# A change to a kernel

A Trainium2 kernel in raw Bass. Each change is traced through the code before it is run; then its result is given, and at the end why.

## The kernel

This version passes the check below. Parts that the changes do not touch are left out, as marked.

~~~python
from contextlib import ExitStack
import numpy as np
import concourse.bass as bass
from concourse import mybir
F32 = mybir.dt.float32
F32R = mybir.dt.float32r
BF16 = mybir.dt.bfloat16
ALU = mybir.AluOpType
ACT = mybir.ActivationFunctionType
AX = mybir.AxisListType
P = 128
BATCH, SEQ = 2, 1024
TOK = BATCH * SEQ
TILES = TOK // P
BLK = 512
BLKS = TOK // BLK
HEADS, DH, SEG, PM = 16, 64, 64, 16
PAIRS = HEADS // 2
KEYS = SEG + PM
ITER = 256
# ... lines 21 to 28 left out
CONVPAD = 6
# ... lines 30 to 34 left out
def alloc(nc, ctx):
    def sb(name, shape, dt=F32):
        return ctx.enter_context(nc.sbuf_tensor(name, shape, dt))
    def ps(name, shape, dt=F32):
        return ctx.enter_context(nc.psum_tensor(name, shape, dt))
    def sem(name):
        return ctx.enter_context(nc.semaphore(name))
    return sb, ps, sem
def stage_modulation(nc, d, g):
    with ExitStack() as ctx:
        sb, ps, sem = alloc(nc, ctx)
        ct = sb("ct", [P, 2, BATCH])
        st = sb("st", [P, 2, BATCH])
        wmod = sb("wmod", [P, 2, 6 * P])
        mag = sb("mag", [P, 2, 2, BATCH])
        sgn = sb("sgn", [P, 2, 2, BATCH])
        mp = ps("mp", [P, 2, 6, BATCH])
        s_c, s_x, s_silu, s_mod, s_dve = sem("m_c"), sem("m_x"), sem("m_silu"), sem("m_mod"), sem("m_dve")
        block = ctx.enter_context(nc.Block())
        @block.sync
        def _(sp):
            sp.dma_start(ct[:, :, :], d["ct"]).then_inc(s_c, 16)
            sp.dma_start(wmod[:, :, :], d["wmod"]).then_inc(s_c, 16)
            sp.dma_start(g.X[:, :], d["xT"]).then_inc(s_x, 16)
# ... lines 59 to 69 left out
        def _(pe):
            pe.wait_ge(s_silu, 1)
            for layer in range(2):
                for v in range(6):
                    mm = nc.tensor.matmul(mp[:, layer, v, :], wmod[:, layer, v * P:(v + 1) * P],
                                          st[:, layer, :], start=True, stop=True)
            mm.then_inc(s_mod, 1)
        @block.vector
        def _(dve):
# ... lines 79 to 85 left out
            for n, v in enumerate((1, 4)):
                nc.vector.tensor_scalar(g.mod[:, :, v, :], g.mod[:, :, v, :], 1.0, None, ALU.add).then_inc(s_dve, 1)
# ... lines 88 to 92 left out
            nc.vector.tensor_scalar(sgn[:, :, :, :], sgn[:, :, :, :], -1.0, None, ALU.add).then_inc(s_dve, 1)
            dve.wait_ge(s_dve, 11)
            nc.vector.tensor_scalar(mag[:, :, :, :], mag[:, :, :, :], 0.25, None, ALU.max).then_inc(s_dve, 1)
            dve.wait_ge(s_dve, 12)
            nc.vector.tensor_tensor(gates, mag[:, :, :, :], sgn[:, :, :, :], ALU.mult).then_inc(s_dve, 1)
def stage_norm(nc, g, tag, layer, half, rms=None, residual=None, loads=(), splits=()):
    norms = 2 if rms else 1
    scale, shift = (1, 0) if half == 0 else (4, 3)
    with ExitStack() as ctx:
        sb, ps, sem = alloc(nc, ctx)
        D, XN, SQ = (sb(tag + n, [P, TOK]) for n in ("D", "XN", "SQ"))
        ST, R = sb(tag + "ST", [P, norms, TILES]), sb(tag + "R", [P, norms, TILES])
        RH, RL = (sb(tag + n, [P, norms, TILES], F32R) for n in ("RH", "RL"))
# ... lines 106 to 119 stand in the diff
        def cols(b):
            return slice(b * BLK, (b + 1) * BLK)
        @block.sync
        def _(sp):
            for dst, src in loads:
                sp.dma_start(dst, src).then_inc(s_load, 16)
            if loads:
                sp.wait_ge(s_load, 16 * len(loads))
        @block.tensor
        def _(pe):
            def mean_square(n, b):
                i = ORDER.index((n, b))
                pe.wait_ge(s_sq, i + 1)
                if i >= 2:
                    pe.wait_ge(s_root, i - 1)
                for t in range(TB):
                    at = slice(b * BLK + t * P, b * BLK + (t + 1) * P)
                    mm = nc.tensor.matmul(ms_ps[:, i % 2, t:t + 1], SQ[:, at], g.mean_col[:, :], start=True, stop=True)
# ... lines 138 to 154 stand in the diff
                if b >= 2:
                    broadcast(0, b - 2)
            for i in range(3, len(ORDER)):
                mean_square(*ORDER[i])
                broadcast(*ORDER[i - 1])
            broadcast(*ORDER[-1])
        @block.scalar
        def _(act):
            nc.scalar.preload_act_table(ACT.Sqrt)
            def root(n, b):
                i = ORDER.index((n, b))
                act.wait_ge(s_ms, i + 1)
                nc.scalar.activation(ST[:, n, TB * b:TB * (b + 1)], ms_ps[:, i % 2, 0:TB], ACT.Sqrt,
# ... lines 168 to 174 stand in the diff
            done = 0
            for i, (n, b) in enumerate(ORDER):
                if n == 0:
                    act.wait_ge(s_cent, b + 1)
                    nc.scalar.activation(SQ[:, cols(b)], d_ps[:, b % 2, :], ACT.Square).then_inc(s_sq, 1)
                else:
                    modulate(b)
                    done += 1
                    act.wait_ge(s_h, b + 1)
                    act.wait_ge(s_ms, ORDER.index((0, b)) + 1)
                    nc.scalar.activation(SQ[:, cols(b)], g.H[:, cols(b)], ACT.Square).then_inc(s_sq, 1)
                if i >= 1:
                    root(*ORDER[i - 1])
                if 4 <= i < 4 + len(splits):
                    if i == 4:
                        act.wait_ge(s_load, 16 * len(loads))
                    raw, high, _ = splits[i - 4]
                    nc.scalar.activation(high, raw, ACT.Copy).then_inc(s_high, 1)
            root(*ORDER[-1])
            for b in range(done, BLKS):
                modulate(b)
        @block.gpsimd
        def _(pool):
            for i, (n, b) in enumerate(ORDER):
                pool.wait_ge(s_inv, 4 * i + 3)
                if i >= 2:
                    pool.wait_ge(s_r, i - 1)
# ... lines 202 to 206 left out
        def _(dve):
            def inverse(n, b):
                i, tiles = ORDER.index((n, b)), slice(TB * b, TB * (b + 1))
                dve.wait_ge(s_root, i + 1)
                nc.vector.reciprocal(R[:, n, tiles], ST[:, n, tiles]).then_inc(s_inv, 1)
                dve.wait_ge(s_inv, 4 * i + 1)
                nc.vector.tensor_copy(RH[:, n, tiles], R[:, n, tiles]).then_inc(s_inv, 1)
                dve.wait_ge(s_inv, 4 * i + 2)
                nc.vector.tensor_tensor(RL[:, n, tiles], R[:, n, tiles], RH[:, n, tiles], ALU.subtract).then_inc(s_inv, 1)
                if i >= 2:
                    dve.wait_ge(s_r, i - 1)
                nc.vector.tensor_tensor(DH[:, i % 2, :].rearrange("p (t k) -> p t k", t=TB),
                                        g.ident[:, :].unsqueeze(1).broadcast_to([P, TB, P]),
                                        RH[:, n, tiles].unsqueeze(2).broadcast_to([P, TB, P]), ALU.mult).then_inc(s_inv, 1)
            def apply(n, b):
# ... lines 222 to 233 stand in the diff
                        for c in range(BLKS):
# ... lines 235 to 241 stand in the diff
                    inverse(*ORDER[i - 1])
                if i >= 2:
                    apply(*ORDER[i - 2])
                if 5 <= i < 5 + len(splits):
                    raw, high, low = splits[i - 5]
                    dve.wait_ge(s_high, i - 4)
                    nc.vector.tensor_tensor(low, raw, high, ALU.subtract)
            inverse(*ORDER[-1])
            for n, b in ORDER[-2:]:
                apply(n, b)
NEIGHBOUR = [i ^ 1 for i in range(32)]
def attention_loads(d, g, sb):
# ... lines 254 to 261 left out
    loads = [(g.Y[:, :], d["wqk"]), (a.wv[:, :], d["wv"]), (a.wo[:, :, :], d["wo"]),
             (a.pmk[:, :, :], d["pmk"]), (a.maskb[:, :], d["maskb"]), (a.identb[:, :], d["identb"])]
    for par in range(2):
        for seg in range(SEGS):
            loads.append((a.V[SEG:KEYS, par, seg, :], d["pmv"]))
    wqk = g.Y[:, :].rearrange("p (a b) -> p a b", b=P)
    halves = [slice(0, PAIRS), slice(PAIRS, 2 * PAIRS)]
    splits = [(a.wv[:, :], a.wvh[:, :], a.wvl[:, :])] + [(wqk[:, h, :], a.wqkh[:, h, :], a.wqkl[:, h, :]) for h in halves]
    return a, loads, splits
def stage_attention(nc, d, g, a):
    with ExitStack() as ctx:
        sb, ps, sem = alloc(nc, ctx)
# ... lines 274 to 276 left out
        T = sb("T", [P, 2, 2, ITER])
# ... lines 278 to 283 left out
        PR = sb("PR", [P, 4, QG, KEYS])
        PT = sb("PT", [KEYS, 4, QG, P])
        OT = sb("OT", [P, 2, PAIRS, ITER])
# ... lines 287 to 291 left out
        s_pm, s_gh, s_gl, s_cs = (sem("a_" + n) for n in ("pm", "gh", "gl", "cs"))
        s_qk, s_rot, s_sin, s_add = (sem("a_" + n) for n in ("qk", "rot", "sin", "add"))
        s_v, s_vev = sem("a_v"), sem("a_vev")
        s_sc, s_mx, s_nm, s_exp, s_sum, s_rc, s_pr = (sem("a_" + n) for n in ("sc", "mx", "nm", "exp", "sum", "rc", "pr"))
        s_tr, s_ptev, s_av, s_oev, s_y, s_yev = (sem("a_" + n) for n in ("tr", "ptev", "av", "oev", "y", "yev"))
# ... lines 297 to 311 left out
        def _(sp):
            def load(n, par):
                src = d["cs"][bass.ds(n, 1), :, :].rearrange("o p n -> (o p) n")
# ... lines 315 to 324 left out
        def _(pe):
            def scores(it, par, u):
# ... lines 327 to 332 left out
                for j in range(QG):
                    for s in range(2):
                        mm = nc.tensor.matmul(
# ... lines 336 to 339 left out
                mm.then_inc(s_sc, 1)
            def transposes(U, u):
# ... lines 342 to 344 left out
                for j in range(QG):
                    mm = nc.tensor.transpose(pt_bank[0:KEYS, u % 2, j, :], PR[:, u % 4, j, :], g.ident[:, :])
                mm.then_inc(s_tr, 1)
            def values(U, u, it, par):
# ... lines 349 to 354 left out
                for j in range(QG):
                    for s in range(2):
                        for odd in range(2):
                            head = 2 * (QG * hh + j) + odd
                            mm = nc.tensor.matmul(o_bank[DH * odd:DH * (odd + 1), j, SEG * s:SEG * (s + 1)],
                                                  V[:, par, 2 * sp_ + s, head * DH:(head + 1) * DH],
                                                  PT[:, (u - 1 + odd) % 4, j, SEG * s:SEG * (s + 1)], start=True, stop=True)
                mm.then_inc(s_av, 1)
            def project_qk(n, par, i):
                if not (isinstance(n, int) and n == 0 and i < 2):
                    pe.wait_ge(s_rot, 2 * (n * ROPES + i - 1))
                for h in range(2):
# ... lines 367 to 369 left out
                    mm = nc.tensor.matmul(out, wqkl[:, c, :], Gh[:, par, :], start=False, stop=True)
                mm.then_inc(s_qk, 1)
# ... lines 372 to 378 left out
            def project_out(it, par, vdone):
                pe.wait_ge(s_oev, (it + 1) * (UNITS // 2))
                pe.wait_ge(s_vev, vdone)
                for hp in range(PAIRS):
                    mm = nc.tensor.matmul(v_bank[:, 0:ITER], wo[:, hp, :], OT[:, par, hp, :],
                                          start=(hp == 0), stop=(hp == PAIRS - 1))
                mm.then_inc(s_y, 1)
# ... lines 386 to 426 left out
        def _(dve):
            def low_block(n, par):
# ... lines 429 to 431 left out
                nc.vector.tensor_tensor(Gl[:, par, :], g.U[:, bass.ds(n * ITER, ITER)], Gh[:, par, :], ALU.subtract).then_inc(s_gl, 1)
# ... lines 433 to 442 left out
            def softmax_a(it, u):
# ... lines 444 to 446 left out
                nc.vector.tensor_reduce(MX[:, u % 2, :], S, AX.X, ALU.max).then_inc(s_mx, 1)
# ... lines 448 to 451 left out
            def softmax_b(it, u):
                U = it * UNITS + u
                dve.wait_ge(s_exp, U + 1)
                nc.vector.tensor_reduce(SM[:, u % 2, :], PR[:, u % 4, :, :], AX.X, ALU.add).then_inc(s_sum, 1)
# ... lines 456 to 481 left out
        def _(pool):
# ... lines 483 to 489 left out
            def add(n, par, i):
# ... lines 491 to 494 left out
                if i % 4 < 2:
                    nc.gpsimd.tensor_tensor(Q[:, par, two, :], T[:, i % 2, :, :], S[:, i % 2, :, :], ALU.add).then_inc(s_add, 1)
                else:
                    nc.gpsimd.tensor_tensor(K[:, par, two, :, 0:SEG], T[:, i % 2, :, :].rearrange("p h (s k) -> p h s k", s=SEGS),
                                            S[:, i % 2, :, :].rearrange("p h (s k) -> p h s k", s=SEGS), ALU.add).then_inc(s_add, 1)
# ... lines 500 to 512 left out
        def _(act):
# ... lines 514 to 523 left out
            def take_pt(U, u, it):
# ... lines 525 to 527 left out
                nc.scalar.activation(PT[:, u % 4, :, :], pt_bank[0:KEYS, u % 2, :, :], ACT.Copy).then_inc(s_ptev, 1)
            def take_v(n, par, v):
# ... lines 530 to 532 left out
                for s in range(2):
                    nc.scalar.activation(V[0:SEG, par, 2 * (v // 2) + s, 512 * (v % 2):512 * (v % 2 + 1)],
                                         v_bank[SEG * s:SEG * (s + 1), :], ACT.Copy).then_inc(s_vev, 1)
            def take_o(U, u, it, par):
# ... lines 537 to 539 left out
                nc.scalar.activation(OT[:, par, QG * hh:QG * (hh + 1), P * sp_:P * (sp_ + 1)], o_bank[:, :, :],
                                     ACT.Copy).then_inc(s_oev, 1)
            def take_y(it):
                act.wait_ge(s_y, it + 3)
                nc.scalar.activation(g.Y[:, bass.ds(it * ITER, ITER)], v_bank[:, 0:ITER], ACT.Copy).then_inc(s_yev, 1)
            def high_block(n, par):
                if not (isinstance(n, int) and n < 2):
                    act.wait_ge(s_v, (n - 1) * (VH // 2))
                nc.scalar.activation(Gh[:, par, :], g.U[:, bass.ds(n * ITER, ITER)], ACT.Copy).then_inc(s_gh, 1)
# ... lines 549 to 579 left out
def stage_route(nc, d, g, r, e):
    with ExitStack() as ctx:
        sb, ps, sem = alloc(nc, ctx)
# ... lines 583 to 591 left out
        SP = sb("SP", [P, TILES, 2, EXPERTS])
        lg = ps("lg", [P, 2, TILES // 2, EXPERTS])
        rt = ps("rt", [P, 2, 4, P])
        s_lg, s_sig, s_v, s_tr, s_ev, s_hh = (sem("r_" + n) for n in ("lg", "sig", "v", "tr", "ev", "hh"))
# ... lines 596 to 601 left out
        def _(pe):
            for t in range(TILES):
                mm = nc.tensor.matmul(lg[:, t // 8, t % 8, :], g.H[:, t * P:(t + 1) * P], gate[:, :], start=True, stop=True)
                if t % 8 == 7:
                    mm.then_inc(s_lg, 1)
            pe.wait_ge(s_v, ROUTE_STEPS)
            for q in range(TILES // 4):
                if q >= 2:
                    pe.wait_ge(s_ev, q - 1)
                for t in range(4):
                    mm = nc.tensor.transpose(rt[:, q % 2, t, :], SP[:, 4 * q + t, :, :], g.ident[:, :])
                mm.then_inc(s_tr, 1)
        @block.gpsimd
        def _(pool):
# ... lines 616 to 619 left out
            for n in range(AHEAD):
                pool.wait_ge(e.s_wh, n + 1)
                nc.gpsimd.tensor_tensor(e.WL[:, n, :, :], e.W[:, n, 0:3, :], e.WH[:, n, 0:3, :], ALU.subtract).then_inc(e.s_wl, 1)
        @block.scalar
        def _(act):
# ... lines 625 to 628 left out
            for b in range(BLKS):
                cols = slice(b * BLK, (b + 1) * BLK)
                nc.scalar.activation(g.Hh[:, cols], g.H[:, cols], ACT.Copy).then_inc(s_hh, 1)
            for n in range(AHEAD):
                act.wait_ge(e.s_ld[n], 16)
                nc.scalar.activation(e.WH[:, n, :, :], e.W[:, n, :, :], ACT.Copy).then_inc(e.s_wh, 1)
            for q in range(TILES // 4):
                act.wait_ge(s_tr, q + 1)
                nc.scalar.activation(g.RT[:, q * BLK:(q + 1) * BLK].rearrange("p (t k) -> p t k", t=4),
                                     rt[:, q % 2, :, :], ACT.Copy).then_inc(s_ev, 1)
        @block.vector
        def _(dve):
# ... lines 641 to 660 left out
            step(nc.vector.scalar_tensor_tensor(out=LOW[:, :, :], in0=EQ[:, :, :], scalar=-BIG, in1=SF[:, :, :],
                                                op0=ALU.mult, op1=ALU.add))
            step(nc.vector.tensor_reduce(per_group(M2), grouped(LOW), AX.X, ALU.max))
            step(nc.vector.tensor_scalar(CNT[:, :, :], CNT[:, :, :], 2.0, -BIG, ALU.is_lt, ALU.mult))
            step(nc.vector.tensor_tensor(CNT[:, :, :], CNT[:, :, :], M1[:, :, :], ALU.add))
            step(nc.vector.tensor_tensor(M2[:, :, :], M2[:, :, :], CNT[:, :, :], ALU.max))
            step(nc.vector.tensor_tensor(GA[:, :, 0:GROUPS], M1[:, :, :], M2[:, :, :], ALU.add))
# ... lines 668 to 673 left out
            step(nc.vector.tensor_scalar(LOW[:, :, :], LOW[:, :, :], 0.0, None, ALU.add))
# ... lines 675 to 680 left out
            step(nc.vector.tensor_reduce(WS[:, :], SF[:, :, :], AX.X, ALU.add))
            step(nc.vector.tensor_scalar(WS[:, :], WS[:, :], 1e-20, None, ALU.add))
# ... lines 683 to 687 left out
            step(nc.vector.tensor_tensor(SP[:, :, 1, :], SF[:, :, :], RH[:, :, :], ALU.subtract))
            assert n == ROUTE_STEPS, n
ROUTE_STEPS = 90
def stage_experts(nc, d, g, e):
# ... lines 692 to 695 left out
    with ExitStack() as ctx:
        sb, ps, sem = alloc(nc, ctx)
        W, WH, WL = e.W, e.WH, e.WL
        zero = sb("zero", [P, BLK], BF16)
        SG, TT = (sb(n, [P, 2, BLK]) for n in ("SG", "TT"))
        HH = sb("HH", [P, 4, BLK])
        HHh, HHl = (sb(n, [P, 4, BLK], F32R) for n in ("HHh", "HHl"))
        g_ps, u_ps, rb_ps, acc = (ps(n, [P, 2, BLK]) for n in ("g_ps", "u_ps", "rb_ps", "acc"))
        s_ld, s_wh, s_wl = e.s_ld, e.s_wh, e.s_wl
        s_z, s_g, s_u, s_rb, s_silu, s_t, s_hh, s_hi, s_lo, s_down, s_out = (
            sem("e_" + n) for n in ("z", "g", "u", "rb", "silu", "t", "hh", "hi", "lo", "down", "out"))
# ... lines 707 to 719 left out
        def cols(half, tb):
            return slice((half * TBS + tb) * BLK, (half * TBS + tb + 1) * BLK)
# ... lines 722 to 727 left out
        def _(sp):
            def body(half, n, k, uses, c):
# ... lines 730 to 732 left out
                sp.dma_start(W[:, k, :, :].rearrange("p a b -> p (a b)"),
                             d["w4"][bass.ds(n - half * CHUNKS, 1), :, :].rearrange("o p n -> (o p) n")).then_inc(s_ld[k], 16)
            runs(sp, body)
        @block.gpsimd
        def _(pool):
            def body(half, n, k, uses, c):
# ... lines 739 to 741 left out
                nc.gpsimd.tensor_tensor(WL[:, k, :, :], W[:, k, 0:3, :], WH[:, k, 0:3, :], ALU.subtract).then_inc(s_wl, 1)
            runs(pool, body)
        @block.tensor
        def _(pe):
# ... lines 746 to 760 left out
            def body(half, n, k, uses, c):
                for tb in range(TBS):
# ... lines 763 to 772 left out
                    three(u_ps[:, tb, :], k, 1, hi, lo, True, True).then_inc(s_u, 1)
# ... lines 774 to 786 left out
        def _(act):
            nc.scalar.preload_act_table(ACT.Silu)
            def round_weights(n, k, uses):
# ... lines 790 to 792 left out
                nc.scalar.activation(WH[:, k, :, :], W[:, k, :, :], ACT.Copy).then_inc(s_wh, 1)
            def high(U, j):
# ... lines 795 to 797 left out
                nc.scalar.activation(HHh[:, j, :], HH[:, j, :], ACT.Copy).then_inc(s_hi, 1)
            def take_sums(half):
                act.wait_ge(s_down, (half + 1) * CHUNKS * TBS)
                for tb in range(TBS):
                    nc.scalar.activation(g.Y[:, cols(half, tb)], acc[:, tb, :], ACT.Copy).then_inc(s_out, 1)
            def body(half, n, k, uses, c):
                for tb in range(TBS):
# ... lines 805 to 809 left out
                    if not early(U, 1):
                        high(U - 1, (j - 1) % 4)
# ... lines 812 to 816 left out
            high(ALL * TBS - 1, 3)
            take_sums(1)
        @block.vector
        def _(dve):
            nc.vector.memset(zero[:, :], 0.0).then_inc(s_z, 1)
            def low(U, j):
# ... lines 823 to 825 left out
                nc.vector.tensor_tensor(HHl[:, j, :], HH[:, j, :], HHh[:, j, :], ALU.subtract).then_inc(s_lo, 1)
            def body(half, n, k, uses, c):
                for tb in range(TBS):
                    U, j = n * TBS + tb, (2 * k + tb) % 4
                    dve.wait_ge(s_silu, U + 1)
                    dve.wait_ge(s_u, U + 1)
                    nc.vector.tensor_tensor(TT[:, tb, :], SG[:, tb, :], u_ps[:, tb, :], ALU.mult).then_inc(s_t, 1)
                    if not early(U, 1):
                        low(U - 1, (j - 1) % 4)
# ... lines 835 to 841 left out
            low(ALL * TBS - 1, 3)
def stage_moe(nc, d, g, r):
    with ExitStack() as ctx:
        sb, _, _ = alloc(nc, ctx)
        g.RT = sb("RT", [P, TOK], F32R)
        g.Hh, g.Hl = sb("Hh", [P, TOK], F32R), sb("Hl", [P, TOK], F32R)
        _, _, sem = alloc(nc, ctx)
        e = Shared()
        e.W = sb("W", [P, RING, 4, P])
        e.WH, e.WL = sb("WH", [P, RING, 4, P], F32R), sb("WL", [P, RING, 3, P], F32R)
        e.s_ld = [sem(f"e_ld{k}") for k in range(RING)]
        e.s_wh, e.s_wl = sem("e_wh"), sem("e_wl")
        stage_route(nc, d, g, r, e)
        stage_experts(nc, d, g, e)
W2 = SEQ + CONVPAD
DIRS = 2
def mamba_loads(d, sb):
# ... lines 859 to 864 stand in the diff
               (m.cb[:, :, :], d["cb"]), (m.dtb[:, :], d["dtb"]), (m.al[:, :], d["alog"]), (m.tri[:, :, :], d["tri"]),
               (m.wp[:, :, :], d["wp"]), (m.op[:, :], d["opT"])]
# ... lines 867 to 881 stand in the diff
        SHIFT = (3, 0)
        FAR = (-2, 2)
        block = ctx.enter_context(nc.Block())
        def blocks(eng, body):
            with eng.Fori(0, BATCH) as b:
                with eng.Fori(0, SEQ // BLK) as h:
                    for j in range(JOBS):
                        body(b, h, j, (b * (SEQ // BLK) + h) * JOBS + j)
        @block.sync
        def _(sp):
            for b in range(BATCH):
                t0 = b * SEQ
                for dst, src in ((U2[0:HD, 0, b, 3:3 + SEQ], g.U[0:HD, t0:t0 + SEQ]),
                                 (U2[HD:P, 0, b, 4:3 + SEQ], g.U[0:HD, t0:t0 + SEQ - 1]),
                                 (U2[0:HD, 1, b, 0:SEQ], g.U[HD:P, t0:t0 + SEQ]),
                                 (U2[HD:P, 1, b, 0:SEQ - 1], g.U[HD:P, t0 + 1:t0 + SEQ])):
                    sp.dma_start(dst, src).then_inc(s_u2, 16)
        @block.gpsimd
        def _(pool):
            nc.gpsimd.memset(U2[0:HD, 0, :, 0:3], 0.0).then_inc(s_pad, 1)
            nc.gpsimd.memset(U2[HD:P, 0, :, 0:4], 0.0).then_inc(s_pad, 1)
            nc.gpsimd.memset(U2[0:HD, 1, :, SEQ:W2], 0.0).then_inc(s_pad, 1)
            nc.gpsimd.memset(U2[HD:P, 1, :, SEQ - 1:W2], 0.0).then_inc(s_pad, 1)
        @block.tensor
        def _(pe):
# ... lines 907 to 928 stand in the diff
            for k in range(2):
                for dr in range(DIRS):
                    nc.tensor.matmul(sum_ps[:, k, 2 * dr:2 * dr + 2, :], m.tri[:, 2 * dr + k, :],
                                     m.AA[:, :, 2 * dr:2 * dr + 2].rearrange("p t h -> p h t"), start=True, stop=True)
            nc.tensor.matmul(sum_ps[:, 2, :, :], g.ones[:, :], m.AA[:, :, :].rearrange("p t h -> p h t"),
                             start=True, stop=True).then_inc(s_sum, 1)
# ... lines 935 to 940 stand in the diff
            act.wait_ge(s_v, 4)
            nc.scalar.activation(LN[:, :, :], W1[:, :, :], ACT.Ln).then_inc(s_act, 1)
            nc.scalar.preload_act_table(ACT.Silu)
            def job(b, h, j, J):
                dr, c = j // 4, j % 4
                act.wait_ge(s_job, J + 1)
                at = bass.ds(b * SEQ + h * BLK, BLK)
                if c < 3:
                    nc.scalar.activation(m.XBC[:, dr, c, at], job_ps[:, j % 4, :], ACT.Silu, bias=cb[:, dr, c:c + 1]).then_inc(s_ev, 1)
                else:
                    nc.scalar.activation(m.SZ[:, dr, at], job_ps[:, j % 4, :], ACT.Silu).then_inc(s_ev, 1)
            blocks(act, job)
            act.wait_ge(s_sum, 1)
            nc.scalar.activation(m.EX[:, :, :, :], sum_ps[:, :, :, :], ACT.Exp).then_inc(s_act, 1)
        @block.vector
        def _(dve):
            n = 0
            def step(ins):
                nonlocal n
                ins.then_inc(s_v, 1)
                n += 1
                dve.wait_ge(s_v, n)
            for dr in range(DIRS):
# ... lines 964 to 969 stand in the diff
            step(nc.vector.tensor_tensor(NV[:, :, :], NV[:, :, :], VV[:, :, :], ALU.min))
            dve.wait_ge(s_act, 2)
            step(nc.vector.tensor_scalar(W1[:, :, :], E[:, :, :], 1.0, None, ALU.add))
            step(nc.vector.tensor_scalar(DD[:, :, :], W1[:, :, :], -1.0, None, ALU.add))
            step(nc.vector.tensor_scalar(IZ[:, :, :], DD[:, :, :], 0.0, None, ALU.is_equal))
            step(nc.vector.tensor_tensor(DD[:, :, :], DD[:, :, :], IZ[:, :, :], ALU.add))
            step(nc.vector.reciprocal(DD[:, :, :], DD[:, :, :]))
            dve.wait_ge(s_act, 3)
            step(nc.vector.tensor_tensor(LN[:, :, :], LN[:, :, :], IZ[:, :, :], ALU.add))
            step(nc.vector.tensor_tensor(LN[:, :, :], LN[:, :, :], E[:, :, :], ALU.mult))
            step(nc.vector.tensor_tensor(LN[:, :, :], LN[:, :, :], DD[:, :, :], ALU.mult))
            step(nc.vector.scalar_tensor_tensor(out=m.DT[:, :, :], in0=VV[:, :, :], scalar=0.0, in1=LN[:, :, :],
                                                op0=ALU.max, op1=ALU.add))
# ... lines 983 to 986 left out
def stage_mamba_scan(nc, g, m):
    SEQS, STEPS = DIRS * BATCH, SEQ // P
    with ExitStack() as ctx:
        sb, ps, sem = alloc(nc, ctx)
# ... lines 991 to 1003 left out
        (s_z, s_cp, s_ar, s_t, s_d, s_ed, s_bt, s_gm, s_dx, s_ds, s_mt, s_y, s_y1, s_y2, s_h1, s_h2, s_yt, s_yev) = (
            sem("s_" + n) for n in ("z", "cp", "ar", "t", "d", "ed", "bt", "gm", "dx", "ds", "mt", "y", "y1", "y2", "h1",
# ... lines 1006 to 1009 left out
        def tile(i, q):
            dr, b = q // BATCH, q % BATCH
            return i + b * STEPS if dr == 0 else i * -1 + (b * STEPS + STEPS - 1)
        def at(i, q, n=P):
            return bass.ds(tile(i, q) * n, n)
# ... lines 1015 to 1026 left out
        def heads(i, q, kind):
            dr = q // BATCH
            return m.EX[:, kind, 2 * dr:2 * dr + 2, bass.ds(tile(i, q), 1)].broadcast_to([P, 2, HD])
        LAST = (STEPS - 1, SEQS - 1)
        @block.scalar
        def _(act):
            nc.scalar.preload_act_table(ACT.Exp)
            def copy(i, q, U):
                if not early(U, SEQS):
                    act.wait_ge(s_y, U - (SEQS - 1))
                nc.scalar.activation(CP[:, q, :, :], m.XBC[:, q // BATCH, :, at(i, q)], ACT.Copy).then_inc(s_cp, 1)
            def body(i, q, U):
# ... lines 1039 to 1043 left out
                act.wait_ge(s_d, U + 1)
# ... lines 1045 to 1048 left out
                nc.scalar.activation(BT[:, q, :], d_ps[:, q % 2, 2, :], ACT.Copy).then_inc(s_bt, 1)
            def take_y(i, q, U):
                act.wait_ge(s_yt, U + 1)
                nc.scalar.activation(m.YB[:, q // BATCH, at(i, q)], yt_ps[:, q % 2, 0, :], ACT.Copy).then_inc(s_yev, 1)
# ... lines 1053 to 1058 left out
        def _(pool):
            def decays(i, q, U):
                dr = q // BATCH
                if not early(U):
                    pool.wait_ge(s_d, U - 1)
                shape = [P, 2, P]
                nc.gpsimd.tensor_tensor(AR[:, q % 2, :, :], m.tri[:, 2 * dr, :].unsqueeze(1).broadcast_to(shape),
                                        m.AA[:, bass.ds(tile(i, q), 1), 2 * dr:2 * dr + 2].rearrange("p o h -> p h o")
# ... lines 1067 to 1082 left out
        def _(pe):
            def phase1(i, q, U):
                dr, k = q // BATCH, q % 2
# ... lines 1086 to 1093 left out
                nc.tensor.matmul(d_ps[:, k, 0:2, :], m.tri[:, 2 * dr + 1, :], AR[:, k, :, :], start=True, stop=True)
                nc.tensor.transpose(d_ps[:, k, 2, :], CP[:, q, 1, :], g.ident[:, :]).then_inc(s_d, 1)
# ... lines 1096 to 1128 left out
        def _(dve):
            nc.vector.memset(HST[:, :, :, :], 0.0).then_inc(s_z, 1)
            def body(i, q, U):
                dr, k = q // BATCH, q % 2
                dve.wait_ge(s_t, U + 1)
                nc.vector.tensor_tensor(GM[:, k, :], t_ps[:, k, 1, :], m.tri[:, 2 * dr, :], ALU.mult).then_inc(s_gm, 1)
# ... lines 1135 to 1137 left out
                nc.vector.tensor_tensor(DX[:, k, :, :], t_ps[:, k, 0, :].rearrange("p (h c) -> p h c", h=2),
                                        m.DT[:, bass.ds(tile(i, q), 1), 2 * dr:2 * dr + 2].rearrange("p o h -> p h o")
# ... lines 1140 to 1146 left out
            def result(i, q, U):
# ... lines 1148 to 1154 left out
                nc.vector.tensor_tensor(YT[:, k, :, :], two(0), YT[:, k, :, :], ALU.add).then_inc(s_y2, 1)
                dve.wait_ge(s_h1, U + 1)
                nc.vector.tensor_tensor(HST[:, q, :, :], two(2), HD1[:, k, :, :], ALU.add).then_inc(s_h2, 1)
# ... lines 1158 to 1160 left out
def stage_mamba_output(nc, g, m):
    with ExitStack() as ctx:
        sb, ps, sem = alloc(nc, ctx)
        wp, op = m.wp, m.op
        YG = sb("YG", [P, DIRS, TOK])
        SQ = sb("oSQ", [P, 2, BLK])
        CAT = sb("CAT", [P, 2, BLK])
        ms_ps, r_ps = ps("oms", [P, 2, BLK]), ps("or", [P, 2, BLK])
        cat_ps, o_ps = ps("cat_ps", [P, 2, BLK]), ps("oo_ps", [P, 2, BLK])
        s_dl = sem("o_dl")
        s_g1, s_g2, s_sq, s_ms, s_st, s_r, s_b, s_yn, s_cat, s_cc, s_o, s_out = (
            sem("o_" + n) for n in ("g1", "g2", "sq", "ms", "st", "r", "b", "yn", "cat", "cc", "o", "out"))
# ... lines 1173 to 1176 left out
        DH, DL = sb("oDH", [P, 2, TB, P], F32R), sb("oDL", [P, 2, TB, P], F32R)
        GN, DS = (g.vec["gn_f"], g.vec["gn_b"]), (g.vec["D_f"], g.vec["D_b"])
        def cols(n):
            return slice((n // 2) * BLK, (n // 2 + 1) * BLK)
# ... lines 1181 to 1187 left out
        def _(pe):
            def mean_square(n):
# ... lines 1190 to 1192 left out
                for t in range(TB):
                    mm = nc.tensor.matmul(ms_ps[:, n % 2, t:t + 1], SQ[:, n % 2, t * P:(t + 1) * P], g.mean_col[:, :],
                                          start=True, stop=True)
                mm.then_inc(s_ms, 1)
            def broadcast(n):
                if n >= 2:
                    pe.wait_ge(s_yn, n - 1)
                pe.wait_ge(s_r, 4 * (n + 1))
                nc.tensor.matmul(r_ps[:, n % 2, :], g.onesr[:, :], DH[:, n % 2, :, :], start=True, stop=False)
                pe.wait_ge(s_dl, n + 1)
                nc.tensor.matmul(r_ps[:, n % 2, :], g.onesr[:, :], DL[:, n % 2, :, :], start=False, stop=True).then_inc(s_b, 1)
            def project(n):
                blk, dr = n // 2, n % 2
# ... lines 1206 to 1219 left out
        def _(act):
# ... lines 1221 to 1226 left out
            def root(n):
                act.wait_ge(s_ms, n + 1)
                nc.scalar.activation(ST[:, n, :], ms_ps[:, n % 2, 0:TB], ACT.Sqrt, bias=g.eps5).then_inc(s_st, 1)
            def take_cat(n):
                blk = n // 2
                if n % 2:
# ... lines 1233 to 1235 left out
                    nc.scalar.activation(CAT[:, blk % 2, :], cat_ps[:, blk % 2, :], ACT.Copy).then_inc(s_cc, 1)
            steps((square, 0), (root, 1), (take_cat, 3))
        @block.gpsimd
        def _(pool):
            def gate(n):
                dr = n % 2
                pool.wait_ge(s_g1, n + 1)
                nc.gpsimd.tensor_tensor(YG[:, dr, cols(n)], YG[:, dr, cols(n)], m.SZ[:, dr, cols(n)], ALU.mult).then_inc(s_g2, 1)
            def diagonal(n):
                pool.wait_ge(s_r, 4 * n + 3)
# ... lines 1246 to 1251 left out
        def _(dve):
            def skip(n):
                dr = n % 2
                nc.vector.scalar_tensor_tensor(out=YG[:, dr, cols(n)], in0=m.XBC[:, dr, 0, cols(n)], scalar=DS[dr],
                                               in1=m.YB[:, dr, cols(n)], op0=ALU.mult, op1=ALU.add).then_inc(s_g1, 1)
            def inverse(n):
                dve.wait_ge(s_st, n + 1)
                nc.vector.reciprocal(R[:, n, :], ST[:, n, :]).then_inc(s_r, 1)
                dve.wait_ge(s_r, 4 * n + 1)
                nc.vector.tensor_copy(RH[:, n, :], R[:, n, :]).then_inc(s_r, 1)
                dve.wait_ge(s_r, 4 * n + 2)
                nc.vector.tensor_tensor(RL[:, n, :], R[:, n, :], RH[:, n, :], ALU.subtract).then_inc(s_r, 1)
                if n >= 2:
                    dve.wait_ge(s_b, n - 1)
                nc.vector.tensor_tensor(DH[:, n % 2, :, :], g.ident[:, :].unsqueeze(1).broadcast_to([P, TB, P]),
                                        RH[:, n, :].unsqueeze(2).broadcast_to([P, TB, P]), ALU.mult).then_inc(s_r, 1)
            def normalise(n):
# ... lines 1269 to 1271 left out
                nc.vector.scalar_tensor_tensor(out=y, in0=y, scalar=GN[n % 2], in1=r_ps[:, n % 2, :],
                                               op0=ALU.mult, op1=ALU.mult).then_inc(s_yn, 1)
            def finish(n):
                blk = n // 2
                if n % 2:
                    dve.wait_ge(s_o, blk + 1)
                    nc.vector.scalar_tensor_tensor(out=g.Y[:, cols(n)], in0=o_ps[:, blk % 2, :], scalar=g.vec["op_b"],
                                                   in1=g.H[:, cols(n)], op0=ALU.add, op1=ALU.add).then_inc(s_out, 1)
            steps((skip, 0), (inverse, 2), (normalise, 3), (finish, 5))
def stage_mamba(nc, g, m):
    with ExitStack() as ctx:
        sb, _, _ = alloc(nc, ctx)
        m.XBC, m.SZ = sb("XBC", [P, DIRS, 3, TOK]), sb("SZ", [P, DIRS, TOK])
        m.DT, m.AA, m.EX = sb("DT", [P, TILES, 4]), sb("AA", [P, TILES, 4]), sb("EX", [P, 3, 4, TILES])
        stage_mamba_project(nc, g, m)
        with ExitStack() as inner:
            m.YB = inner.enter_context(nc.sbuf_tensor("YB", [P, DIRS, TOK], F32))
# ... lines 1289 to 1297 left out
def stage_ffn(nc, g, f, out):
    CH = HID1 // P
    with ExitStack() as ctx:
        sb, ps, sem = alloc(nc, ctx)
# ... lines 1302 to 1304 left out
        PA, PR = sb("PA", [P, TILES, BLOCKS16 + FTOP]), sb("fPR", [P, TILES, BLOCKS16 + FTOP])
        T8, MK = sb("fT8", [P, TILES, 8]), sb("MK", shape, BF16)
        MKT = sb("MKT", [BLOCKS16, TOK], BF16)
        HR = sb("HR", [P, CH, TOK])
        lg = ps("flg", [P, 512])
        mt_ps = ps("mt_ps", [BLOCKS16, 8, P], BF16)
        h_ps, mb_ps, y_ps = ps("fh", [P, 2, BLK]), ps("fmb", [P, 2, BLK]), ps("fy", [P, 2, BLK])
        s_lg, s_v, s_exp, s_mt, s_mev, s_h, s_hr, s_mb, s_hm, s_y, s_yb, s_x, s_out = (
            sem("f_" + n) for n in ("lg", "v", "exp", "mt", "mev", "h", "hr", "mb", "hm", "y", "yb", "x", "out"))
        JOBS = BLKS * CH
        def cols(b):
            return slice(b * BLK, (b + 1) * BLK)
        block = ctx.enter_context(nc.Block())
        @block.sync
        def _(sp):
            for b in range(BLKS):
                sp.wait_ge(s_x, b + 1)
                sp.dma_start(out[:, cols(b)], g.X[:, cols(b)]).then_inc(s_out, 16)
            sp.wait_ge(s_out, 16 * BLKS)
        @block.tensor
        def _(pe):
            for t in range(TILES):
                mm = nc.tensor.matmul(lg[:, t * BLOCKS16:(t + 1) * BLOCKS16], g.H[:, t * P:(t + 1) * P], wr[:, :],
                                      start=True, stop=True)
            mm.then_inc(s_lg, 1)
            for J in range(JOBS):
                if J >= 2:
                    pe.wait_ge(s_hr, J - 1)
                nc.tensor.matmul(h_ps[:, J % 2, :], w1[:, (J % CH) * P:(J % CH + 1) * P], g.H[:, cols(J // CH)],
                                 start=True, stop=True).then_inc(s_h, 1)
            pe.wait_ge(s_v, FFN_STEPS)
            for half in range(2):
                if half:
                    pe.wait_ge(s_mev, 1)
                for t in range(8):
                    mm = nc.tensor.transpose(mt_ps[:, t, :], MK[:, 8 * half + t, :], identb[:, :])
                mm.then_inc(s_mt, 1)
            for J in range(JOBS + 1):
# ... lines 1343 to 1348 left out
                if J >= 1:
# ... lines 1350 to 1354 left out
                    mm = nc.tensor.matmul(y_ps[:, b % 2, :], w2[:, c, :], HR[:, c, cols(b)], start=(c == 0), stop=(c == CH - 1))
                    if c == CH - 1:
                        mm.then_inc(s_y, 1)
        @block.scalar
        def _(act):
            nc.scalar.preload_act_table(ACT.Exp)
            for J in range(JOBS):
# ... lines 1362 to 1364 left out
                act.wait_ge(s_h, J + 1)
                nc.scalar.activation(HR[:, J % CH, cols(J // CH)], h_ps[:, J % 2, :], ACT.Relu,
                                     bias=b1[:, J % CH:J % CH + 1]).then_inc(s_hr, 1)
            for half in range(2):
                act.wait_ge(s_mt, half + 1)
                nc.scalar.activation(MKT[:, half * SEQ:(half + 1) * SEQ].rearrange("e (t k) -> e t k", t=8),
                                     mt_ps[:, :, :], ACT.Copy).then_inc(s_mev, 1)
            for b in range(BLKS):
                act.wait_ge(s_y, b + 1)
                nc.scalar.activation(g.Y[:, cols(b)], y_ps[:, b % 2, :], ACT.Identity, bias=g.vec["b2"]).then_inc(s_yb, 1)
        @block.vector
        def _(dve):
# ... lines 1377 to 1385 left out
            step(nc.vector.tensor_tensor(V[:, :, :], lg[:, 0:TILES * BLOCKS16].rearrange("p (t e) -> p t e", t=TILES),
                                         br[:, :].unsqueeze(1).broadcast_to(shape), ALU.add))
            step(nc.vector.tensor_reduce(MX[:, :], V[:, :, :], AX.X, ALU.max))
            step(nc.vector.tensor_tensor(V[:, :, :], V[:, :, :], over(MX), ALU.subtract))
# ... lines 1390 to 1393 left out
            step(nc.vector.tensor_reduce(SM[:, :], V[:, :, :], AX.X, ALU.add))
# ... lines 1395 to 1402 left out
            for J in range(JOBS):
                at = HR[:, J % CH, cols(J // CH)]
                dve.wait_ge(s_mb, J + 1)
                dve.wait_ge(s_hr, J + 1)
                nc.vector.tensor_tensor(at, at, mb_ps[:, J % 2, :], ALU.mult).then_inc(s_hm, 1)
            for b in range(BLKS):
                batch = b * BLK // SEQ
                dve.wait_ge(s_yb, b + 1)
                nc.vector.scalar_tensor_tensor(out=g.X[:, cols(b)], in0=g.Y[:, cols(b)],
                                               scalar=g.mod[:, 1, 5, batch:batch + 1], in1=g.X[:, cols(b)],
                                               op0=ALU.mult, op1=ALU.add).then_inc(s_x, 1)
FFN_STEPS = 43
VECS = ("g_norm", "norm_w", "op_b", "b2", "gn_f", "gn_b", "D_f", "D_b")
def program(nc, d, out):
    with ExitStack() as ctx:
        sb, _, _ = alloc(nc, ctx)
        g = Shared()
        g.X, g.H, g.U, g.Y = (sb(n, [P, TOK]) for n in ("X", "H", "U", "Y"))
        g.mod, g.vecs = sb("mod", [P, 2, 6, BATCH]), sb("vecs", [P, len(VECS)])
        g.ident, g.center, g.ones = (sb(n, [P, P]) for n in ("ident", "center", "ones"))
        g.onesr = sb("onesr", [P, P], F32R)
        g.mean_col, g.eps = sb("mean_col", [P, 1]), sb("eps", [P, 2])
        g.eps5, g.eps_machine = g.eps[:, 0:1], g.eps[:, 1:2]
        g.vec = {n: g.vecs[:, i:i + 1] for i, n in enumerate(VECS)}
        stage_modulation(nc, d, g)
        with ExitStack() as scope:
            a, loads, splits = attention_loads(d, g, alloc(nc, scope)[0])
            stage_norm(nc, g, "n0", 0, 0, rms=(g.vec["g_norm"], g.eps_machine), loads=loads, splits=splits)
            stage_attention(nc, d, g, a)
        with ExitStack() as scope:
            r, loads = route_loads(d, alloc(nc, scope)[0])
            stage_norm(nc, g, "n1", 0, 1, residual=(0, 2), loads=loads)
# ... lines 1435 to 1441 stand in the diff
            stage_norm(nc, g, "n3", 1, 1, residual=(1, 2), loads=loads)
            stage_ffn(nc, g, f, out)
def constants():
    def bits(a):
        return np.ascontiguousarray((np.ascontiguousarray(a, np.float32).view(np.uint32) >> 16).astype(np.uint16))
    inv = (1.0 / np.float32(10000.0) ** (np.arange(0, DH, 2, dtype=np.float32) / np.float32(DH))).astype(np.float32)
    ang = np.repeat(np.arange(SEQ, dtype=np.float32)[:, None] * inv, 2, axis=-1)
    sign = np.where(np.arange(DH) % 2 == 0, np.float32(-1), np.float32(1))
    cs = np.stack([np.cos(ang), np.sin(ang) * sign])
    cs = np.tile(cs.transpose(2, 1, 0), (2, BATCH, 1))
# ... lines 1452 to 1466 left out
def layouts(x, sel):
# ... lines 1468 to 1494 left out
    L["wz"] = np.stack([np.concatenate([m[:, 0:P], np.zeros((HD, P), m.dtype)]) for m in inw], 1)
    wdt = np.zeros((P, 4), np.float32)
    wdt[0:HD, 0:2], wdt[HD:P, 2:4] = inw[0][:, 4 * P:], inw[1][:, 4 * P:]
    L["wdt"] = wdt
    cw = [a[f"L1_attn_{k}_conv_w"].T for k in dirs]
    L["cw"] = np.stack([np.stack([np.repeat(m[[3 - 2 * q, 2 - 2 * q]], HD, axis=0) for q in range(2)], 1) for m in cw], 1)
    L["cb"] = np.stack([a[f"L1_attn_{k}_conv_b"].reshape(3, P).T for k in dirs], 1)
    L["dtb"] = np.broadcast_to(np.concatenate([a[f"L1_attn_{k}_dt_bias"] for k in dirs]), (P, 4))
# ... lines 1503 to 1511 left out
def kernel(**inputs):
# ... lines 1513 to 1523 left out
    return np.ascontiguousarray(r.results[0]["out_xT"].T).reshape(BATCH, SEQ, P)
~~~

## The check

Each version is built for the chip and then run in the instruction-level simulator with its race detector on. The run must end, and the outputs must be finite and agree with the reference within bounds. A version can fail by a data race, a semaphore race, a deadlock, NaN or inf, wrong values, a read of memory that it has not written, or a refusal by the build. The simulator fills memory that was never written with NaN and refuses most reads of bytes that still belong to an earlier tile.

## Change 1, to the kernel above

~~~diff
--- before.py
+++ after.py
@@ -106,14 +106,13 @@
         DH, DL = (sb(tag + n, [P, 2, BLK], F32R) for n in ("DH", "DL"))
         d_ps, ms_ps, r_ps = (ps(tag + n, [P, 2, BLK]) for n in ("d_ps", "ms_ps", "r_ps"))
         s_cent, s_d, s_sq, s_ms, s_root, s_inv = (sem(tag + n) for n in ("cent", "d", "sq", "ms", "root", "inv"))
-        s_r, s_xn, s_h = (sem(tag + n) for n in ("r", "xn", "h"))
+        s_r, s_ap, s_h = (sem(tag + n) for n in ("r", "ap", "h"))
         s_dl = sem(tag + "dl")
-        s_u = sem(tag + "u") if rms else None
-        s_res = sem(tag + "res") if residual else None
         s_load = sem(tag + "load") if loads else None
         s_high = sem(tag + "high") if splits else None
         block = ctx.enter_context(nc.Block())
         TB = BLK // P
+        RES = BLKS if residual else 0
         ORDER = [(0, b) for b in range(BLKS)]
         if rms:
             ORDER = [(0, 0), (0, 1), (0, 2), (0, 3), (1, 0), (1, 1), (1, 2), (1, 3)]
@@ -138,17 +137,17 @@
                 mm.then_inc(s_ms, 1)
             def broadcast(n, b):
                 i = ORDER.index((n, b))
-                for m, c in ORDER[max(i - 2, 0):max(i - 1, 0)]:
-                    pe.wait_ge(s_xn if m == 0 else s_u, c + 1)
+                if i >= 2:
+                    pe.wait_ge(s_ap, i - 1)
                 pe.wait_ge(s_inv, 4 * (i + 1))
                 nc.tensor.matmul(r_ps[:, i % 2, :], g.onesr[:, :], DH[:, i % 2, :], start=True, stop=False)
                 pe.wait_ge(s_dl, i + 1)
                 nc.tensor.matmul(r_ps[:, i % 2, :], g.onesr[:, :], DL[:, i % 2, :], start=False, stop=True).then_inc(s_r, 1)
             for b in range(BLKS):
                 if residual:
-                    pe.wait_ge(s_res, b + 1)
+                    pe.wait_ge(s_d, b + 1)
                 if b >= 2:
-                    pe.wait_ge(s_d, b - 1)
+                    pe.wait_ge(s_d, RES + b - 1)
                 nc.tensor.matmul(d_ps[:, b % 2, :], g.center[:, :], g.X[:, cols(b)], start=True, stop=True).then_inc(s_cent, 1)
                 if b >= 1:
                     mean_square(0, b - 1)
@@ -168,7 +167,7 @@
                                      bias=(rms[1] if n else g.eps5)).then_inc(s_root, 1)
             def modulate(b):
                 batch = b * BLK // SEQ
-                act.wait_ge(s_xn, b + 1)
+                act.wait_ge(s_ap, b + 1)
                 nc.scalar.activation(g.H[:, cols(b)], XN[:, cols(b)], ACT.Identity,
                                      scale=g.mod[:, layer, scale, batch:batch + 1],
                                      bias=g.mod[:, layer, shift, batch:batch + 1]).then_inc(s_h, 1)
@@ -222,12 +221,12 @@
                 i = ORDER.index((n, b))
                 dve.wait_ge(s_r, i + 1)
                 if n == 0:
-                    dve.wait_ge(s_d, b + 1)
-                    nc.vector.tensor_tensor(XN[:, cols(b)], D[:, cols(b)], r_ps[:, i % 2, :], ALU.mult).then_inc(s_xn, 1)
+                    dve.wait_ge(s_d, RES + b + 1)
+                    nc.vector.tensor_tensor(XN[:, cols(b)], D[:, cols(b)], r_ps[:, i % 2, :], ALU.mult).then_inc(s_ap, 1)
                 else:
                     dve.wait_ge(s_h, b + 1)
                     nc.vector.scalar_tensor_tensor(out=g.U[:, cols(b)], in0=g.H[:, cols(b)], scalar=rms[0],
-                                                   in1=r_ps[:, i % 2, :], op0=ALU.mult, op1=ALU.mult).then_inc(s_u, 1)
+                                                   in1=r_ps[:, i % 2, :], op0=ALU.mult, op1=ALU.mult).then_inc(s_ap, 1)
             for i, (n, b) in enumerate(ORDER):
                 if n == 0:
                     if residual and b == 0:
@@ -235,7 +234,7 @@
                             batch = c * BLK // SEQ
                             nc.vector.scalar_tensor_tensor(out=g.X[:, cols(c)], in0=g.Y[:, cols(c)],
                                                            scalar=g.mod[:, residual[0], residual[1], batch:batch + 1],
-                                                           in1=g.X[:, cols(c)], op0=ALU.mult, op1=ALU.add).then_inc(s_res, 1)
+                                                           in1=g.X[:, cols(c)], op0=ALU.mult, op1=ALU.add).then_inc(s_d, 1)
                     dve.wait_ge(s_sq, ORDER.index((0, b)) + 1)
                     nc.vector.tensor_copy(D[:, cols(b)], d_ps[:, b % 2, :]).then_inc(s_d, 1)
                 if i >= 1:
@@ -859,6 +858,7 @@
     m = Shared()
     m.wx, m.cw = sb("wx", [P, DIRS, 3 * P]), sb("cw", [P, DIRS, 2, 3 * P])
     m.wz, m.wdt = sb("wz", [P, DIRS, P]), sb("wdt", [P, 4])
+    m.wzh, m.wzl = (sb(n, [P, DIRS, P], F32R) for n in ("wzh", "wzl"))
     m.cb, m.dtb, m.al = sb("cb", [P, DIRS, 3]), sb("dtb", [P, 4]), sb("al", [P, 4])
     m.tri, m.wp, m.op = sb("tri", [P, 4, P]), sb("wp", [P, DIRS, HD]), sb("op", [P, P])
     return m, [(m.wx[:, :, :], d["wxbc"]), (m.cw[:, :, :, :], d["cw"]), (m.wz[:, :, :], d["wz"]), (m.wdt[:, :], d["wdt"]),
@@ -867,15 +867,18 @@
 def stage_mamba_project(nc, g, m):
     with ExitStack() as ctx:
         sb, ps, sem = alloc(nc, ctx)
-        U2 = sb("U2", [P, DIRS, BATCH, W2])
+        U2h, U2l = (sb(n, [P, DIRS, BATCH, W2], F32R) for n in ("U2h", "U2l"))
+        U2 = U2l[:, :, :, :].bitcast(F32)
+        wch, wcl = (sb(n, [P, DIRS, 2, 3 * P], F32R) for n in ("wch", "wcl"))
         wc = sb("wc", [P, DIRS, 2, 3 * P])
-        wx, cw, wz, wdt, cb, dtb, al = m.wx, m.cw, m.wz, m.wdt, m.cb, m.dtb, m.al
+        wx, cw, wdt, cb, dtb, al = m.wx, m.cw, m.wdt, m.cb, m.dtb, m.al
         A = sb("A", [P, 4])
         shape = [P, TILES, 4]
         VV, NV, E, W1, DD, IZ, LN = (sb(n, shape) for n in ("VV", "NV", "E", "W1", "DD", "IZ", "LN"))
         job_ps = ps("job_ps", [P, 4, BLK])
         dt_ps = ps("dt_ps", shape)
         sum_ps = ps("sum_ps", [P, 3, 4, TILES])
+        s_u2h, s_u2l, s_wch, s_wcl = (sem("p_" + n) for n in ("u2h", "u2l", "wch", "wcl"))
         s_u2, s_pad, s_wc, s_dt, s_v, s_act, s_job, s_ev, s_sum = (
             sem("p_" + n) for n in ("u2", "pad", "wc", "dt", "v", "act", "job", "ev", "sum"))
         JOBS = 4 * DIRS
@@ -907,22 +910,21 @@
             for t in range(TILES):
                 mm = nc.tensor.matmul(dt_ps[:, t, :], g.U[:, t * P:(t + 1) * P], wdt[:, :], start=True, stop=True)
             mm.then_inc(s_dt, 1)
-            pe.wait_ge(s_pad, 4)
-            pe.wait_ge(s_u2, 128)
-            pe.wait_ge(s_wc, 1)
+            pe.wait_ge(s_wcl, 1)
+            pe.wait_ge(s_u2l, DIRS * BATCH)
             def job(b, h, j, J):
                 dr, c = j // 4, j % 4
                 pe.wait_ge(s_ev, J + 1)
                 base = dr * BATCH * W2 + SHIFT[dr]
-                flat = U2[:, :, :, :].rearrange("p a b c -> p (a b c)")
-                if c < 3:
-                    for q in range(2):
-                        mm = nc.tensor.matmul(job_ps[:, j % 4, :], wc[:, dr, q, c * P:(c + 1) * P],
-                                              flat[:, bass.ds(b * W2 + h * BLK + (base + q * FAR[dr]), BLK)],
-                                              start=(q == 0), stop=(q == 1))
-                else:
-                    mm = nc.tensor.matmul(job_ps[:, j % 4, :], wz[:, dr, :],
-                                          flat[:, bass.ds(b * W2 + h * BLK + base, BLK)], start=True, stop=True)
+                high, low = (t[:, :, :, :].rearrange("p a b c -> p (a b c)") for t in (U2h, U2l))
+                pairs = 2 if c < 3 else 1
+                for q in range(pairs):
+                    wh, wl = ((wch[:, dr, q, c * P:(c + 1) * P], wcl[:, dr, q, c * P:(c + 1) * P]) if c < 3 else
+                              (m.wzh[:, dr, :], m.wzl[:, dr, :]))
+                    at = bass.ds(b * W2 + h * BLK + (base + q * FAR[dr]), BLK)
+                    nc.tensor.matmul(job_ps[:, j % 4, :], wh, high[:, at], start=(q == 0), stop=False)
+                    nc.tensor.matmul(job_ps[:, j % 4, :], wh, low[:, at], start=False, stop=False)
+                    mm = nc.tensor.matmul(job_ps[:, j % 4, :], wl, high[:, at], start=False, stop=(q == pairs - 1))
                 mm.then_inc(s_job, 1)
             blocks(pe, job)
             pe.wait_ge(s_v, PROJECT_STEPS)
@@ -935,6 +937,13 @@
         @block.scalar
         def _(act):
             act.sem_inc(s_ev, 4)
+            act.wait_ge(s_wc, 1)
+            nc.scalar.activation(wch[:, :, :, :], wc[:, :, :, :], ACT.Copy).then_inc(s_wch, 1)
+            act.wait_ge(s_pad, 4)
+            act.wait_ge(s_u2, 128)
+            for dr in range(DIRS):
+                for b in range(BATCH):
+                    nc.scalar.activation(U2h[:, dr, b, :], U2[:, dr, b, :], ACT.Copy).then_inc(s_u2h, 1)
             nc.scalar.activation(A[:, :], al[:, :], ACT.Exp).then_inc(s_act, 1)
             act.wait_ge(s_v, 3)
             nc.scalar.activation(E[:, :, :], NV[:, :, :], ACT.Exp).then_inc(s_act, 1)
@@ -964,6 +973,12 @@
                 mm = nc.vector.tensor_tensor(wc[:, dr, :, :], cw[:, dr, :, :],
                                              wx[:, dr, :].unsqueeze(1).broadcast_to([P, 2, 3 * P]), ALU.mult)
             mm.then_inc(s_wc, 1)
+            dve.wait_ge(s_wch, 1)
+            nc.vector.tensor_tensor(wcl[:, :, :, :], wc[:, :, :, :], wch[:, :, :, :], ALU.subtract).then_inc(s_wcl, 1)
+            for dr in range(DIRS):
+                for b in range(BATCH):
+                    dve.wait_ge(s_u2h, dr * BATCH + b + 1)
+                    nc.vector.tensor_tensor(U2l[:, dr, b, :], U2[:, dr, b, :], U2h[:, dr, b, :], ALU.subtract).then_inc(s_u2l, 1)
             dve.wait_ge(s_dt, 1)
             step(nc.vector.tensor_tensor(VV[:, :, :], dt_ps[:, :, :], dtb[:, :].unsqueeze(1).broadcast_to(shape), ALU.add))
             step(nc.vector.tensor_scalar(NV[:, :, :], VV[:, :, :], -1.0, None, ALU.mult))
@@ -1435,7 +1450,8 @@
             stage_moe(nc, d, g, r)
         with ExitStack() as scope:
             m, loads = mamba_loads(d, alloc(nc, scope)[0])
-            stage_norm(nc, g, "n2", 1, 0, rms=(g.vec["norm_w"], g.eps5), residual=(0, 5), loads=loads)
+            stage_norm(nc, g, "n2", 1, 0, rms=(g.vec["norm_w"], g.eps5), residual=(0, 5), loads=loads,
+                       splits=[(m.wz[:, :, :], m.wzh[:, :, :], m.wzl[:, :, :])])
             stage_mamba(nc, g, m)
         with ExitStack() as scope:
             f, loads = ffn_loads(d, alloc(nc, scope)[0])
~~~

### Trace

1. The hunks in order.
- H1: `s_xn` and `s_u` become one `s_ap`; `s_res` is dropped; `RES = BLKS if residual else 0`.
- H2: `broadcast` waits on `s_ap >= i - 1`; the centering matmuls wait on `s_d >= b + 1` and `s_d >= RES + b - 1`.
- H3: `modulate` waits on `s_ap`.
- H4: `apply` waits on `s_d >= RES + b + 1`; both forms increment `s_ap`.
- H5: the residual updates of `g.X` increment `s_d`.
- H6: new F32R tensors `wzh`, `wzl`.
- H7: new F32R `U2h`, `U2l`, `wch`, `wcl`; `U2` becomes an F32 view of `U2l`; four new semaphores.
- H8: TensorE waits on `s_wcl`, `s_u2l`; each job issues three F32R matmuls per `q` into `job_ps`.
- H9: ScalarE writes `wch` and `U2h`.
- H10: VectorE writes `wcl`, and `U2l` in place.
- H11: stage `n2` gets one split, for `wz`.

2. Does `s_d` still count correctly (H2, H4, H5)? All increments come from VectorE, whose queue is strict FIFO. With a residual, the four `g.X` updates give values 1 to 4, and the copies into `D` give 5 to 8. Centering b=0 waits for 1 and b=3 waits for 4, each its own `g.X` block. For b=2, `RES + b - 1` is 5, the copy of `D` block 0 out of `d_ps[:, 0]`. For b=3 it is 6. `apply(0, 3)` waits for 8, the last copy. Without a residual RES is 0 and the old values return. The residual updates precede every VectorE wait in the loop, so no cycle forms.

3. Does `s_ap` follow `ORDER` (H2 to H4)? VectorE runs `apply(*ORDER[i - 2])` and then `ORDER[-2:]`, so apply of index i brings `s_ap` to i+1. `broadcast` at i=2 waits for 1, which is apply 0, the last reader of `r_ps[:, 0]`. At i=7 it waits for 6, apply 5, slot 1. `modulate(b)` waits for b+1, and the `n == 0` applies hold indices 0 to 3, so the value names `XN` block b. These waits are equivalent to the old ones.

4. Who writes `wzh` and `wzl` (H6, H11)? In `n2`, `ORDER` has 8 entries and `len(splits)` is 1. ScalarE at i=4 waits `s_load >= 16 * len(loads)`, the full count, and copies `wz` into `wzh`. VectorE at i=5 waits `s_high >= 1` and writes `wzl`. Shapes are all `[P, 2, 128]`. The `wzl` write carries no increment of its own; its order against the matmul of the next stage follows from later VectorE increments that TensorE waits for, such as `s_wcl`.

5. SBUF space (H6, H7), in bytes per partition during `stage_mamba_project`. `X,H,U,Y` take 32768; `mod`, `vecs`, the four constant matrices and `eps` take about 2200. The loads take 3072 + 6144 + 1024 + 2048 (new) + 2048 + 512 + 512 + 72 = 15432. `XBC` takes 49152, `SZ` 16384, and `DT`, `AA`, `EX` 1280. `U2h` and `U2l` take 2·2·1030·4 = 16480 each; `wch`, `wcl`, `wc` take 18432; the small tiles take about 1800. The total is near 170,400 bytes, about 166 KiB, well under 208 KiB. PSUM is unchanged.

6. Ordering in the new chain (H8 to H10).
- ScalarE waits `s_wc >= 1` before reading `wc`; VectorE waits `s_wch >= 1` before `wcl`.
- ScalarE waits `s_pad >= 4` and `s_u2 >= 128`, which is 8 DMAs times 16, before reading `U2`.
- VectorE waits `s_u2h >= dr * BATCH + b + 1`, values 1 to 4, so ScalarE has finished reading slice (dr, b) before VectorE overwrites it.
- TensorE waits `s_wcl >= 1` and `s_u2l >= 4`. These carry the removed waits on `s_pad`, `s_u2` and `s_wc` through the chain.

Is there a cycle? TensorE increments `s_dt` before its new waits, and ScalarE's wait on `s_v >= 3` comes after its four copies. VectorE reaches `s_dt` after its subtractions, and each of its waits is met.

7. Is every byte of `U2` written before the new full-row reads of 1030 columns (H9)? The old code read only windows. For direction 1, the DMA covers 0:1024 on the lower partitions and the memset covers `SEQ:W2`; the upper partitions get 0:1023 and `SEQ - 1:W2`. That row is complete. For direction 0, the DMAs write `3:3 + SEQ` and `4:3 + SEQ`, ending at column 1027, and the memsets cover `0:3` and `0:4`. Columns 1027 to 1029 of direction 0 are never written on any partition. The line `activation(U2h[:, dr, b, :], U2[:, dr, b, :], ACT.Copy)` reads them on its first trip, dr=0, b=0.

8. What do those bytes hold? The stage `n2` closed just before and allocated from the same position after the loads: `D`, `XN`, `SQ` at 24576 bytes, then small tiles and `DH`, `DL`, about 33 KiB in all. `XBC` and `SZ` cover that range, so `U2l` lies about 83 KiB beyond the loads, near 133 KiB in the partition. The attention scope held weights, `V`, and many working tiles, and the expert stage held `RT`, `Hh`, `Hl`, the weight rings and `HH` tiles. Some of those sizes are left out, but the attention stage plausibly reached that address. The twelve bytes per row then still belong to an earlier tile, and the simulator refuses that read.

9. If those bytes were instead fresh NaN, would it reach an output? Direction 0 windows start at `h * BLK + 3` and `h * BLK + 1`; with h=1 the last ends at 512 + 3 + 512 = 1027, exclusive. Direction 1 ends at 512 + 2 + 512 = 1026. The matmuls never touch columns 1027 to 1029, so NaN would sit only in `U2h` and `U2l`. The bad read happens either way.

10. Operand legality (H7, H8). The DMAs write through the F32 view, so source and destination dtypes match and no cast falls on the SP queue. Each job accumulates in one bank, `job_ps[:, j % 4, :]`, with `start` only on the first matmul, N=512, and full 128 columns. Both operands are F32R. The DMAs and memsets write F32 bytes into a tensor that a float32r matmul later reads, after VectorE rewrites them as F32R. The Trainium skill does not say whether the build accepts this, so a refusal remains possible.

11. Weighing. The semaphore merges in steps 2 and 3 close, the new chain in step 6 is ordered, and space fits. The read in step 7 of columns 1027 to 1029 of `U2[:, 0, b, :]` is certain on every schedule. A build refusal over the bitcast would come earlier but rests on nothing printed. The forecast is a refused read of memory that this tensor never wrote.

Verdict before the run: it reads memory that it has not written, or goes out of bounds (chance of passing: 17 in 100).

### Result

The version read memory that it had not written, or went out of bounds.

~~~text
RuntimeError: Attempt to read data for sbuf tensor U2l (id: 121) accessed memory that's potentially conflicting with
  - K (line 37, 
~~~

## Trying a fix

Step 7 found it: `U2l` (id: 121) is the storage behind `U2`, whose direction 0 columns 1027 to 1029 nothing writes. As step 8 expected, an earlier tile, `K` (line 37, the `sb` helper), still owns bytes there. The message is cut after that.

~~~diff
--- before.py
+++ after.py
@@ -902,4 +902,5 @@
         @block.gpsimd
         def _(pool):
+            nc.gpsimd.memset(U2[:, 0, :, 3 + SEQ:W2], 0.0).then_inc(s_pad, 1)
             nc.gpsimd.memset(U2[0:HD, 0, :, 0:3], 0.0).then_inc(s_pad, 1)
             nc.gpsimd.memset(U2[HD:P, 0, :, 0:4], 0.0).then_inc(s_pad, 1)
@@ -940,5 +941,5 @@
             act.wait_ge(s_wc, 1)
             nc.scalar.activation(wch[:, :, :, :], wc[:, :, :, :], ACT.Copy).then_inc(s_wch, 1)
-            act.wait_ge(s_pad, 4)
+            act.wait_ge(s_pad, 5)
             act.wait_ge(s_u2, 128)
             for dr in range(DIRS):
~~~

The fifth memset writes columns 1027 to 1029 of direction 0 on all partitions and both batches, so every row is complete before ScalarE reads it. It overlaps no DMA or other memset. ScalarE's only wait on `s_pad` now counts all five, and the copies and subtractions carry that order onward. The space total is unchanged. What remains is a fault the refused read may have hidden in the later F32R matmuls or their values. Chance of passing: 88 in 100.

The patched version failed with a data race.

~~~text
RaceCondition: Serialization hazard (Pool instruction with Q7 core 4 writing SBUF partitions 64-79 then Pool instruction with Q7 core 0 writing SBUF partitions 64-79): the earlier instruction is Pool instruction #250 and engine Pool is only synchronized with Pool instructions through #249 when the current instruction issues; two Q7 cores both reading, or both writing, the same 16 SBUF partitions at the same time can corrupt data and hang the Pool engine (seen on trn2 hardware). Make the Pool engine wait for the earlier instruction's completion before it issues the current one.
Earlier instruction:
I-5607 :  PL Memset out=[dt.float32@U2l_set+1027:[[4120, 128], [1030, 2], [1, 3]]] mode=Const constant=0  update:S[p_pad]++1
Current instruction:
I-5609 :  PL Memset out=[dt.float32@U2l_set+263680:[[4120, 64], [1030, 2], [1, 4]]] mode=Const constant=0  update:S[p_pad]++1
~~~

### A second try, on top of the first

The unwritten read is not what this run reports; the first patch fell short by bringing a race of its own. Instruction I-5607 is the added memset: offset 1027, 128 partitions, 3 columns. Instruction I-5609 is the existing memset of `U2[HD:P, 0, :, 0:4]`: its offset 263680 is 64 times the row of 4120, and it covers 64 partitions and 4 columns. Q7 cores are counted from an operand's start partition, so partitions 64-79 belong to core 4 in the first and to core 0 in the second. The columns are disjoint, but two cores may write the same 16 partitions at once, and nothing makes Pool wait. The repair must keep one core per partition. Splitting the added memset at `HD` does so: every memset on the upper half then starts at partition 64. `s_pad` then reaches 6. No further wait is needed, and the other memsets stay as they were.

~~~diff
--- before.py
+++ after.py
@@ -902,5 +902,6 @@
         @block.gpsimd
         def _(pool):
-            nc.gpsimd.memset(U2[:, 0, :, 3 + SEQ:W2], 0.0).then_inc(s_pad, 1)
+            nc.gpsimd.memset(U2[0:HD, 0, :, 3 + SEQ:W2], 0.0).then_inc(s_pad, 1)
+            nc.gpsimd.memset(U2[HD:P, 0, :, 3 + SEQ:W2], 0.0).then_inc(s_pad, 1)
             nc.gpsimd.memset(U2[0:HD, 0, :, 0:3], 0.0).then_inc(s_pad, 1)
             nc.gpsimd.memset(U2[HD:P, 0, :, 0:4], 0.0).then_inc(s_pad, 1)
@@ -941,5 +942,5 @@
             act.wait_ge(s_wc, 1)
             nc.scalar.activation(wch[:, :, :, :], wc[:, :, :, :], ACT.Copy).then_inc(s_wch, 1)
-            act.wait_ge(s_pad, 5)
+            act.wait_ge(s_pad, 6)
             act.wait_ge(s_u2, 128)
             for dr in range(DIRS):
~~~

All six memsets now start at partition 0 or 64 and cover 64 partitions, so cores 0 to 3 serve the same partitions within each half, as in the four memsets that passed before. The same bytes are filled, and ScalarE waits for all six increments. The risk left is a fault later in the kernel that this early stop still hides, such as the new F32R chain or its values. Chance of passing: 89 in 100.

The patched version passed the check.

The run confirms that the extra memsets complete the direction 0 rows and that splitting at `HD` removes the Pool race; the patched version was not run on a chip. The patch ends the refused read by filling bytes whose values no matmul window reads, so for that read it only quiets the check. The second try's sentence that the repair must keep one core per partition is too strict: a wait on the Pool engine for the added memset's completion, as the message asks, would also order the two writes. It gives up no part of the change and costs two more Pool memsets. Limiting the direction 0 copy and subtraction to columns 0 to 1026 would be another place to mend, which no run tested.

## Why change 1 failed

The first deciding rule is the check's: the simulator refuses most reads of bytes that still belong to an earlier tile, and it refused this one. In the original kernel only the matmul windows read `U2`, and no window reaches the gap, so it did no harm. By the code only the checker objects to that read, because the copy and subtraction are elementwise and no matmul window reaches those columns; no chip run is shown.

The first try's race falls under a second rule. In a Pool compute instruction the Q7 cores are counted from the operand's start partition, and consecutive Pool instructions are no barrier between cores, as the Trainium skill's page on the GPSIMD engine states of the latter. The hazard of two cores on the same 16 partitions is real on trn2. The original memsets were protected because each starts at 0 or `HD` and covers 64 partitions.

The trace in hindsight. Step 7 decided the first run, by listing the writers of `U2` against the 1030-column read. Step 8 is false in "about 83 KiB beyond the loads, near 133 KiB in the partition", which takes thousands of bytes for KiB: by the sizes of step 5, `U2l` starts 49152 + 16384 + 1280 + 16480 = 83296 bytes beyond the loads, about 81 KiB, and near 133,700 bytes counted from the kernel's first tensor `X`, about 131 KiB. Its sum for stage `n2`, 24576 + 8192 + 512 = 33280 bytes, holds, and its conclusion does not change. Step 8 guessed the earlier owner from left-out sizes. The runs reached the simulator, which settles step 10's doubt over the bitcast for the build. The first try's forecast checked the new memset for overlapping bytes but not for the cores that serve its partitions. The patched version keeps the unsignalled `wzl` write of step 4.

To carry over. When a change adds a whole-row read, such as a high/low split, of a padded buffer that was read only through windows, list the DMA and memset ranges per direction and partition half and check that they cover every byte that the new read takes, or limit the read to the written columns. When a Pool compute instruction is added beside others on the same partitions, check also that each partition keeps the same Q7 core, counted from each operand's start partition, or that Pool waits for the earlier instruction's completion.
